# A change to a kernel

A Trainium2 kernel in raw Bass. Each change is traced through the code before it is run; then its result is given, and at the end why.

## The inputs

From the reference program:

~~~python
kernel_name = 'mk_sandwich_d2_jaxref_r8_e8e8c6'
~~~

The reference program's inputs, by name, type and shape:

~~~text
L0_attn_x: float32 [4, 512, 256]
L0_attn_W_in: float32 [1156, 256]
L0_attn_conv_w: float32 [640, 4]
L0_attn_conv_b: float32 [640]
L0_attn_A_log: float32 [4]
L0_attn_dt_bias: float32 [4]
L0_attn_D: float32 [4]
L0_attn_W_out: float32 [256, 512]
L0_ffn_W1: float32 [1024, 256]
L0_ffn_W2: float32 [256, 1024]
L0_ffn_W3: float32 [1024, 256]
L1_attn_memory: float32 [256, 128]
L1_attn_Wq: float32 [1024, 256]
L1_attn_Wk: float32 [1024, 128]
L1_attn_Wv: float32 [1024, 128]
L1_attn_Wo: float32 [256, 1024]
L1_attn_log_beta: float32 [8]
L1_attn_g_state: float32 [256]
L1_attn_b_state: float32 [256]
L1_attn_g_mem: float32 [128]
L1_attn_b_mem: float32 [128]
L1_ffn_ln1_w: float32 [256]
L1_ffn_ln2_w: float32 [256]
L1_ffn_kv_d_w: float32 [256, 64]
L1_ffn_q_d_w: float32 [256, 64]
L1_ffn_k_u_w: float32 [64, 128]
L1_ffn_v_u_w: float32 [64, 256]
L1_ffn_q_u_w: float32 [64, 128]
L1_ffn_rope_k_w: float32 [256, 128]
L1_ffn_rope_q_w: float32 [64, 128]
L1_ffn_o_w: float32 [256, 256]
L1_ffn_sh_gate: float32 [256, 128]
L1_ffn_sh_up: float32 [256, 128]
L1_ffn_sh_down: float32 [128, 256]
L1_ffn_r_gate: float32 [7, 256, 128]
L1_ffn_r_up: float32 [7, 256, 128]
L1_ffn_r_down: float32 [7, 128, 256]
L1_ffn_router_w: float32 [256, 7]
L1_ffn_router_b: float32 [7]
~~~

## The kernel

This version passes the check below. Parts that the changes do not touch are left out, as marked.

~~~python
from contextlib import ExitStack
import itertools
import numpy as np
import concourse.bass as bass
from concourse import mybir
F32 = mybir.dt.float32
BF16 = mybir.dt.bfloat16
ALU = mybir.AluOpType
ACT = mybir.ActivationFunctionType
AX = mybir.AxisListType
P = 128
B, S, D = 4, 512, 256
TPB = S // P
TILES = B * TPB
# ... lines 15 to 22 left out
KN = NMEM // P
# ... lines 24 to 40 left out
def norm_stats(dve, src, stats, mv):
    dve.bn_stats(stats, src)
    dve.drain()
    return dve.bn_aggr(mv, stats)
def load_block(nc, T):
    with nc.Block() as block:
        @block.gpsimd
        def _(pool):
            pool.memset(T["half_neg"][:], -0.5)
            pool.memset(T["eps"][:], EPS)
            pool.memset(T["eps_ssm"][:], EPS_SSM)
def layer0_block(nc, T, dram):
    X, ident, tri, vec, w_in, w_out = (T[n] for n in ("X", "ident", "tri", "vec", "w_in", "w_out"))
# ... lines 54 to 57 left out
    with ExitStack() as ctx:
        def sb(name, shape, dt=F32):
            return ctx.enter_context(nc.sbuf_tensor(name, shape, dt))
        def sem(name):
            sems.append(nc.alloc_semaphore(name=name))
            return sems[-1]
# ... lines 64 to 76 left out
        mv = sb("m_mv", [P, TPB, 2])
        var_eps = sb("m_var_eps", [P, TPB])
        rstd = sb("m_rstd", [P, TPB])
        xn = T["m_xn"]
# ... lines 81 to 112 left out
        omv = sb("m_omv", [P, 2])
        ove = sb("m_ove", [P, 1])
        ors = sb("m_ors", [P, 1])
        onorm = sb("m_onorm", [P, D])
# ... lines 117 to 130 left out
        mv_ready, rstd_ready, xn_ready = sem("m_mv_ready"), sem("m_rstd_ready"), sem("m_xn_ready")
        xnT_in_psum, xnT_ready = sem("m_xnT_in_psum"), sem("m_xnT_ready")
        proj_done, conv_in_ready, conv_ready, silu_ready = (sem("m_" + n) for n in (
            "proj_done", "conv_in_ready", "conv_ready", "silu_ready"))
        dt_done, z_done, z_ready = sem("m_dt_done"), sem("m_z_done"), sem("m_z_ready")
        a_ready, nabs_ready, expn_ready, dA_ready = (sem("m_" + n) for n in (
            "a_ready", "nabs_ready", "expn_ready", "dA_ready"))
        xt_in_psum, xt_ready, bc_in_psum, cb_ready, cs_done, seg_ready, exp_ready = (sem("m_" + n) for n in (
            "xt_in_psum", "xt_ready", "bc_in_psum", "cb_ready", "cs_done", "seg_ready", "exp_ready"))
        xd_ready, xds_ready, W_ready, y_done, st_done, state_ready, yv_ready = (sem("m_" + n) for n in (
            "xd_ready", "xds_ready", "W_ready", "y_done", "st_done", "state_ready", "yv_ready"))
        ms_ready, rms_ready, yz_ready, yzT_in_psum, yzT_ready, o_done, omv_ready, ors_ready, x_ready = (
            sem("m_" + n) for n in ("ms_ready", "rms_ready", "yz_ready", "yzT_in_psum", "yzT_ready", "o_done",
                                    "omv_ready", "ors_ready", "x_ready"))
        fly_ready, had_done, w2h_ready = sem("f_fly_ready"), sem("f_had_done"), sem("f_w2h_ready")
        f_mv_ready, f_rstd_ready, f_xn_ready = sem("f_mv_ready"), sem("f_rstd_ready"), sem("f_xn_ready")
        f_xnT_in_psum, f_xnT_ready = sem("f_xnT_in_psum"), sem("f_xnT_ready")
        gate_done, up_done, gate_ready, hidden_ready = (sem("f_" + n) for n in (
            "gate_done", "up_done", "gate_ready", "hidden_ready"))
        f_o_done, f_omv_ready, f_ors_ready, f_x_ready = (sem("f_" + n) for n in (
            "o_done", "omv_ready", "ors_ready", "x_ready"))
# ... lines 152 to 162 left out
        def _(sp):
            sp.dma_start(X[:, 0:TPB, :], dram["x"][:, 0:TPB, :]).then_inc(T["s_x"], 16)
# ... lines 165 to 168 left out
            sp.dma_start(X[:, TPB:, :], dram["x"][:, TPB:, :]).then_inc(T["s_xs"], 16)
# ... lines 170 to 174 left out
        def _(dve):
            dve.memset(conv_in[:, :, 0:DCONV - 1], 0.0)
            def row_stats(b):
                dve.wait_ge(T["s_x"] if b == 0 else T["s_xs"], 16)
                for t in range(TPB):
                    dve.bn_stats(stats[:, t, :], X[:, b * TPB + t, :])
                dve.drain()
                for t in range(TPB):
                    last = dve.bn_aggr(mv[:, t, :], stats[:, t, :])
                last.then_inc(mv_ready, 1)
            def normed_rows(b):
                dve.wait_ge(rstd_ready, b + 1)
                if b >= 2:
                    dve.wait_ge(f_xnT_in_psum, b - 1)
                for t in range(TPB):
                    last = dve.tensor_scalar(xn[:, t, :], X[:, b * TPB + t, :], mv[:, t, 0:1], rstd[:, t:t + 1],
                                             ALU.subtract, ALU.mult)
                last.then_inc(xn_ready, 1)
            def f_row_stats(f):
                dve.wait_ge(x_ready, at(f, TPB, TPB))
                for t in range(TPB):
                    dve.bn_stats(f_stats[:, t, :], X[:, f * TPB + t, :])
# ... lines 197 to 200 left out
            def f_normed_rows(f):
                dve.wait_ge(f_rstd_ready, f + 1)
                dve.wait_ge(xnT_in_psum, min(f + 2, B))
                for t in range(TPB):
                    last = dve.tensor_scalar(xn[:, t, :], X[:, f * TPB + t, :], f_mv[:, t, 0:1], f_rstd[:, t:t + 1],
                                             ALU.subtract, ALU.mult)
# ... lines 207 to 265 left out
            def f_out(f, t):
# ... lines 267 to 269 left out
                dve.tensor_scalar(f_onorm[:], bank[t % 2][:, 0:D], f_omv[:, t, 0:1], f_ors[:, t:t + 1],
                                  ALU.subtract, ALU.mult)
                dve.drain()
                dve.tensor_tensor(X[:, f * TPB + t, :], X[:, f * TPB + t, :], f_onorm[:], ALU.add).then_inc(f_x_ready, 1)
            def chunk_sums(b, t):
# ... lines 275 to 283 left out
                dve.tensor_reduce(cs_k[:], diag[:], AX.X, ALU.add)
                dve.drain()
                dve.tensor_tensor(seg[:], cs, heads(cs_k[:]), ALU.subtract)
                dve.tensor_tensor(left[:], cs[:, :, P - 1], cs_k[:], ALU.subtract)
# ... lines 288 to 309 left out
            def chunk_stats(b, t):
                dve.wait_ge(o_done, at(b, TPB, t + 1))
                norm_stats(dve, bank[O][:, 0:D], ostats[:], omv[:]).then_inc(omv_ready, 1)
            def chunk_out(b, t):
                dve.wait_ge(ors_ready, at(b, TPB, t + 1))
                dve.tensor_scalar(onorm[:], bank[O][:, 0:D], omv[:, 0:1], ors[:, 0:1], ALU.subtract, ALU.mult)
                dve.drain()
                dve.tensor_tensor(X[:, b * TPB + t, :], X[:, b * TPB + t, :], onorm[:], ALU.add).then_inc(x_ready, 1)
# ... lines 318 to 380 left out
        def _(pool):
            skip_h = col("skip")
            four = lambda ap: ap.rearrange("p (h q) -> p h q", h=NH0)
            def row_rstd(b):
                pool.wait_ge(mv_ready, b + 1)
                pool.tensor_tensor(var_eps[:], mv[:, :, 1], T["eps"][:, 0:TPB], ALU.add)
                pool.drain()
                pool.tensor_tensor(rstd[:], var_eps[:], T["half_neg"][:, 0:TPB], ALU.pow).then_inc(rstd_ready, 1)
            def f_row_rstd(f):
# ... lines 390 to 392 left out
                pool.tensor_tensor(f_rstd[:], f_var_eps[:], T["half_neg"][:, 0:TPB], ALU.pow).then_inc(f_rstd_ready, 1)
# ... lines 394 to 408 left out
            def gate_rms(b, t):
# ... lines 410 to 412 left out
                pool.tensor_tensor(rms[:], ms_eps[:], T["half_neg"][:, 0:1], ALU.pow).then_inc(rms_ready, 1)
            def out_rstd(b, t):
                pool.wait_ge(omv_ready, at(b, TPB, t + 1))
                pool.tensor_tensor(ove[:], omv[:, 1:2], T["eps"][:, 0:1], ALU.add)
                pool.drain()
                pool.tensor_tensor(ors[:], ove[:], T["half_neg"][:, 0:1], ALU.pow).then_inc(ors_ready, 1)
            def f_out_rstd(f, t):
# ... lines 420 to 424 left out
                pool.tensor_tensor(f_ors[:, t:t + 1], f_ove[:, t:t + 1], T["half_neg"][:, 0:1],
                                   ALU.pow).then_inc(f_ors_ready, 1)
# ... lines 427 to 452 left out
            pool.wait_ge(xn_ready, 1)
            src, to, span = T["w2"], T["fly"], 1
            while span < HT:
# ... lines 456 to 458 left out
                last = pool.tensor_tensor(o[:, :, 1, :], a[:, :, 0, :], a[:, :, 1, :], ALU.subtract)
# ... lines 460 to 466 left out
        def _(act):
            act.wait_ge(T["s_small"], 16 * len(LOAD_SMALL))
            act.activation(neg_a[:], col("A_log"), ACT.Exp).then_inc(a_ready, 1)
            def columns(b):
                act.wait_ge(xnT_in_psum, b + 1)
                for k in range(KD):
                    last = act.activation(xnT[:, k, :], bank[CS + k][:], ACT.Copy)
                last.then_inc(xnT_ready, 1)
# ... lines 475 to 584 left out
        def _(pe):
            pe.wait_ge(T["s_small"], 16 * len(LOAD_SMALL))
            def columns(b):
                pe.wait_ge(xn_ready, b + 1)
                for k in range(KD):
                    for t in range(TPB):
                        last = pe.transpose(bank[CS + k][:, t * P:(t + 1) * P], xn[:, t, k * P:(k + 1) * P], ident[:])
                last.then_inc(xnT_in_psum, 1)
            def f_columns(f):
# ... lines 594 to 596 left out
                for k in range(KD):
                    for t in range(TPB):
                        last = pe.transpose(bank[F_GATE + k][:, t * P:(t + 1) * P], xn[:, t, k * P:(k + 1) * P], ident[:])
                last.then_inc(f_xnT_in_psum, 1)
            def project_steps(b):
                pe.wait_ge(xnT_ready, b + 1)
# ... lines 603 to 713 left out
            def chunk_out(b, t):
                pe.wait_ge(yzT_ready, at(b, TPB, t + 1))
                if b or t:
                    pe.wait_ge(x_ready, at(b, TPB, t))
# ... lines 718 to 769 left out
def join_block(nc, T):
    X, ident, vec, w1, w3, fly, G1, G2, G3 = (T[n] for n in ("X", "ident", "vec", "w1", "w3", "fly", "G1", "G2", "G3"))
    memory, wq, wk, wv, wo = (T[n] for n in ("memory", "wq", "wk", "wv", "wo"))
    w2h = T["w2"]
    xn, f_stats, f_mv, f_var_eps, f_rstd, f_xnT, act_gate, half, f_ostats, f_omv, f_ove, f_ors, f_onorm = (T[n] for n in (
# ... lines 775 to 777 left out
    first = (B - 1) * TPB
    with ExitStack() as ctx:
        def sb(name, shape, dt=F32):
            return ctx.enter_context(nc.sbuf_tensor(name, shape, dt))
        def sem(name):
            return ctx.enter_context(nc.semaphore(name))
# ... lines 784 to 786 left out
        mv = sb("w_mv", [P, KN, 2])
        var_eps = sb("w_var_eps", [P, KN])
        rstd = sb("w_rstd", [P, KN])
# ... lines 790 to 796 left out
        mv_ready, rstd_ready, mn_ready, mnT_in_psum, mnT_ready, beta_ready, half_beta, kv_done, kt_ready, vt_ready = (
            sem("w_" + n) for n in ("mv_ready", "rstd_ready", "mn_ready", "mnT_in_psum", "mnT_ready", "beta_ready",
                                    "half_beta", "kv_done", "kt_ready", "vt_ready"))
        g_done, act_out, dve_out = sem("w_g_done"), sem("w_act_out"), sem("w_dve_out")
        f_mv_ready, f_rstd_ready, f_xn_ready, f_xnT_in_psum, f_xnT_ready = (
            sem("j_" + n) for n in ("f_mv_ready", "f_rstd_ready", "f_xn_ready", "f_xnT_in_psum", "f_xnT_ready"))
        gate_done, up_done, gate_ready, hidden_ready, o_done, omv_ready, ors_ready, x_ready = (
            sem("j_" + n) for n in ("gate_done", "up_done", "gate_ready", "hidden_ready", "o_done", "omv_ready", "ors_ready",
                                    "x_ready"))
# ... lines 806 to 814 left out
        def _(dve):
            def f_row_stats():
                for t in range(TPB):
                    dve.bn_stats(f_stats[:, t, :], X[:, first + t, :])
# ... lines 819 to 822 left out
            def f_normed_rows():
                dve.wait_ge(f_rstd_ready, 1)
                for t in range(TPB):
                    last = dve.tensor_scalar(xn[:, t, :], X[:, first + t, :], f_mv[:, t, 0:1], f_rstd[:, t:t + 1],
                                             ALU.subtract, ALU.mult)
                last.then_inc(f_xn_ready, 1)
            def memory_stats():
# ... lines 830 to 833 left out
                for r in range(KN):
                    last = dve.bn_aggr(mv[:, r, :], stats[:, r, :])
                last.then_inc(mv_ready, 1)
            def memory_rows():
                dve.wait_ge(rstd_ready, 1)
                for r in range(KN):
                    last = dve.tensor_scalar(mn[:, r, :], memory[:, r, :], mv[:, r, 0:1], rstd[:, r:r + 1], ALU.subtract,
# ... lines 841 to 858 left out
            def f_out(t):
                dve.wait_ge(ors_ready, t + 1)
                dve.tensor_scalar(f_onorm[:], bank[out_bank(t)][:, 0:D], f_omv[:, t, 0:1], f_ors[:, t:t + 1],
                                  ALU.subtract, ALU.mult)
                dve.drain()
                dve.tensor_tensor(X[:, first + t, :], X[:, first + t, :], f_onorm[:], ALU.add).then_inc(x_ready, 1)
# ... lines 865 to 885 left out
        def _(pool):
            half_neg, eps = T["half_neg"], T["eps"]
# ... lines 888 to 890 left out
            pool.tensor_tensor(f_rstd[:], f_var_eps[:], half_neg[:, 0:TPB], ALU.pow).then_inc(f_rstd_ready, 1)
            pool.wait_ge(mv_ready, 1)
            pool.tensor_tensor(var_eps[:], mv[:, :, 1], eps[:, 0:KN], ALU.add)
            pool.drain()
            pool.tensor_tensor(rstd[:], var_eps[:], half_neg[:, 0:KN], ALU.pow).then_inc(rstd_ready, 1)
            for t in range(TPB):
# ... lines 897 to 899 left out
                pool.tensor_tensor(f_ors[:, t:t + 1], f_ove[:, t:t + 1], half_neg[:, 0:1], ALU.pow).then_inc(ors_ready, 1)
# ... lines 901 to 941 left out
        def _(pe):
# ... lines 943 to 984 left out
            for k in range(KD):
                for t in range(TPB):
                    last = pe.transpose(bank[F_GATE + k][:, t * P:(t + 1) * P], xn[:, t, k * P:(k + 1) * P], ident[:])
# ... lines 988 to 1019 left out
LANES = 4
UNITS = TILES * STEPS
TOP = 8
class Unit:
    def __init__(self, m):
        self.m, self.live = m, 0 <= m < UNITS
        self.lane, self.step = m % LANES, m // LANES % STEPS
        self.tile = m // (LANES * STEPS) * LANES + self.lane
        self.first, self.last = self.step == 0, self.step == STEPS - 1
def memory_block(nc, T, dram):
    X, ident, vec, G1, G2, G3 = (T[n] for n in ("X", "ident", "vec", "G1", "G2", "G3"))
    col = lambda name, k: vec[:, VEC[name][0] + k:VEC[name][0] + k + 1]
    with ExitStack() as ctx:
        def sb(name, shape, dt=F32):
            return ctx.enter_context(nc.sbuf_tensor(name, shape, dt))
        def sem(name):
            return ctx.enter_context(nc.semaphore("r_" + name))
        bank = ctx.enter_context(nc.psum_tensor("r_bank", [P, 8, 512], F32))
        SC, TB, ROWS, OUT = 0, 4, 6, 7
        scores = bank[:, SC:SC + NPAIR, :].rearrange("p b (two n) -> p (b two) n", two=2)
        spare = T["mem_arena"]
        ending = TILES - LANES
        big = NHM * NMEM
        u = [spare[:, l * big:(l + 1) * big].rearrange("p (h n) -> p h n", h=NHM) for l in range(LANES - 1)]
        u.append(sb("r_u", [P, NHM, NMEM])[:])
        wT = sb("r_wT", [P, LANES, NHM, KN, P])
        top = sb("r_top", [P, LANES, NHM, TOP])
        PAD = TOP // 2
        fold = [sb(f"r_fold{i}", [P, LANES, 2 * NHM, PAD + TOP]) for i in range(3)]
        mean8 = sb("r_mean8", [P, LANES, NHM, TOP])
        room = sb("r_room", [P, LANES, NHM, TOP])
        back = sb("r_back", [P, LANES, NHM, TOP])
        neg8 = sb("r_neg8", [P, LANES, NHM])
        inv_k = sb("r_inv_k", [P, NHM, TOP])
        neg_inv_k = sb("r_neg_inv_k", [P, NHM, TOP])
        inv_n = sb("r_inv_n", [P, NHM])
        moments = sb("r_moments", [P, LANES, NHM, 3])
        spread = sb("r_spread", [P, LANES, NHM])
        meansq = sb("r_meansq", [P, LANES, NHM])
        s2 = sb("r_s2", [P, LANES, NHM])
        root = sb("r_root", [P, LANES, NHM])
        inv = sb("r_inv", [P, LANES, NHM])
        shift = sb("r_shift", [P, LANES, NHM])
        stats = sb("r_stats", [P, LANES, 6])
        mv = sb("r_mv", [P, LANES, 2])
        var2 = sb("r_var2", [P, LANES])
        rstd = sb("r_rstd", [P, LANES])
        xn = sb("r_xn", [P, 2, D])
        xnT = sb("r_xnT", [P, 2, KD, P])
        ostats = sb("r_ostats", [P, 6])
        omv = sb("r_omv", [P, 2])
        ove = sb("r_ove", [P, 1])
# ... lines 1072 to 1081 stand in the diff
        clear_ready, troot_ready, back_ready, bound_ready, start_ready = (sem(n) for n in (
            "clear_ready", "troot_ready", "back_ready", "bound_ready", "start_ready"))
        clipped, dve_clipped, moments_ready, inv_ready, s2_ready, root_ready, shift_ready = (
            [sem(f"{n}{k}") for k in range(PASSES)] for n in (
                "clipped", "dve_clipped", "moments_ready", "inv_ready", "s2_ready", "root_ready", "shift_ready"))
        dve_weights, pool_weights, wT_in_psum, wT_ready = (sem(n) for n in (
            "dve_weights", "pool_weights", "wT_in_psum", "wT_ready"))
        out_done, ostats_ready, ors_ready, x_ready = (sem(n) for n in ("out_done", "ostats_ready", "ors_ready", "x_ready"))
        block = ctx.enter_context(nc.Block())
        def out_rows(a):
            return bank[:, ROWS if a.tile > ending and a.tile % 2 else OUT, 0:D]
        def dve_heads(a):
            return tuple(range(NHM)) if a.m == UNITS - 1 else DVE_HEADS
        def pool_heads(a):
            return () if a.m == UNITS - 1 else POOL_HEADS
        def means(a):
            return moments[:, a.lane, :, 1]
        def of_tile(a, per=1, n=1):
            return a.tile * per + n
        def of_unit(a, per=1, n=1):
            return a.m * per + n
        @block.sync
        def _(sp):
            for name in LOAD_MOE:
                sp.dma_start(T[name][:], dram[name]).then_inc(T["s_moe"], 16)
            for name in LOAD_EXP:
                sp.dma_start(T[name][:], dram[name]).then_inc(T["s_exp"], 16)
        @block.vector
        def _(dve):
            def tile_stats(a):
                if not (a.live and a.first):
                    return
# ... lines 1114 to 1127 stand in the diff
                for h in heads:
                    if h % 2 == 0:
                        dve.wait_ge(scores_done, of_unit(a, NPAIR, h // 2 + 1))
                    last = dve.max(top[:, a.lane, h, :], scores[:, h, :])
                    if h == NHM - 1:
                        last.then_inc(top_ready, 1)
            def clear(a):
                if not a.live:
                    return
                dve.wait_ge(room_ready, of_unit(a))
                dve.tensor_scalar(room[:, a.lane], room[:, a.lane], 0.0, None, ALU.max).then_inc(clear_ready, 1)
            def bound(a):
                if not a.live:
                    return
                dve.wait_ge(back_ready, of_unit(a))
                dve.tensor_tensor(back[:, a.lane], back[:, a.lane], fold[0][:, a.lane, 0:NHM, PAD:], ALU.min)
                dve.drain()
                dve.tensor_reduce(neg8[:, a.lane], back[:, a.lane], AX.X, ALU.max, negate=True).then_inc(bound_ready, 1)
            def clip(a, k, *heads):
                if not a.live:
                    return
                dve.wait_ge(shift_ready[k - 1], of_unit(a))
                for h in heads:
                    last = dve.tensor_scalar(u[a.lane][:, h, :], u[a.lane][:, h, :], shift[:, a.lane, h:h + 1], 0.0,
                                             ALU.add, ALU.max)
                    if h % 2:
                        last.then_inc(dve_clipped[k], 1)
            def take_moments(a, k, *pairs):
                if not a.live:
                    return
                for p in pairs:
                    if p in DVE_CLIPS[k]:
                        dve.wait_ge(dve_clipped[k], of_unit(a, len(DVE_CLIPS[k]), DVE_CLIPS[k].index(p) + 1))
                    else:
                        dve.wait_ge(clipped[k], of_unit(a, NPAIR - len(DVE_CLIPS[k]), p + 1 - sum(q < p for q in DVE_CLIPS[k])))
                    last = dve.bn_stats(moments[:, a.lane, 2 * p:2 * p + 2, :].rearrange("p two c -> p (two c)"),
                                        u[a.lane][:, 2 * p:2 * p + 2, :].rearrange("p two n -> p n two"))
                    if p == NPAIR - 1:
                        last.then_inc(moments_ready[k], 1)
            def invert(a, k):
                if not a.live:
                    return
                dve.wait_ge(moments_ready[k], of_unit(a))
                dve.reciprocal(inv[:, a.lane], means(a)).then_inc(inv_ready[k], 1)
            def weights(a, *heads):
                if not a.live:
                    return
                dve.wait_ge(shift_ready[PASSES - 1], of_unit(a))
                for h in heads:
                    dve.tensor_scalar(u[a.lane][:, h, :], u[a.lane][:, h, :], shift[:, a.lane, h:h + 1], 0.0, ALU.add,
                                      ALU.max).then_inc(dve_weights, 1)
            def out_stats(a):
                if not (a.live and a.last):
                    return
                dve.wait_ge(out_done, of_tile(a))
                norm_stats(dve, out_rows(a), ostats[:], omv[:]).then_inc(ostats_ready, 1)
            def out_norm(a):
# ... lines 1185 to 1194 stand in the diff
                dve.drain()
                for t in range(TPB):
                    last = dve.bn_aggr(T["e_mv"][:, t, :], T["e_stats"][:, t, :])
                last.then_inc(T["s_e_stats"], 1)
            def first_batch_rows():
                dve.wait_ge(T["s_e_rms"], 1)
                for t in range(TPB):
                    last = dve.tensor_scalar(T["e_xr"][:, t, :], X[:, t, :], T["e_mv"][:, t, 0:1],
                                             T["e_rms"][:, t:t + 1], ALU.subtract, ALU.mult)
                last.then_inc(T["s_e_xr"], 1)
            for n in range(FIRST_SLOT, LAST_SLOT + 1):
                if n == LAST_SLOT - 3:
                    first_batch_stats()
                if n == LAST_SLOT - 1:
                    first_batch_rows()
                largest(Unit(n - 4), 6, 7)
                take_moments(Unit(n - 5), 1, 0)
# ... lines 1212 to 1218 stand in the diff
                take_moments(Unit(n - 6), 3, 0)
                tile_stats(Unit(n + 4))
                clear(Unit(n - 4))
                weights(Unit(n - 7), 4)
                if n - 7 == UNITS - 1:
                    weights(Unit(n - 7), 5, 6, 7)
                clip(Unit(n - 6), 3, 6)
                take_moments(Unit(n - 6), 3, 1)
                bound(Unit(n - 4))
                clip(Unit(n - 6), 3, 7)
                take_moments(Unit(n - 6), 3, 2, 3)
                out_stats(Unit(n - 8))
                take_moments(Unit(n - 4), 0, 0)
                invert(Unit(n - 6), 3)
                take_moments(Unit(n - 4), 0, 1)
                take_moments(Unit(n - 5), 2, 0)
                out_norm(Unit(n - 8))
                take_moments(Unit(n - 4), 0, 2)
                largest(Unit(n - 3), 0, 1)
                take_moments(Unit(n - 4), 0, 3)
                weights(Unit(n - 6), 0)
                largest(Unit(n - 3), 2, 3)
                take_moments(Unit(n - 5), 2, 1)
                invert(Unit(n - 4), 0)
                take_moments(Unit(n - 5), 2, 2)
                largest(Unit(n - 3), 4)
                take_moments(Unit(n - 5), 2, 3)
                largest(Unit(n - 3), 5)
# ... lines 1247 to 1252 stand in the diff
                pool.memset(inv_k[:, :, k:k + 1], 1.0 / (k + 1))
                pool.memset(neg_inv_k[:, :, k:k + 1], -1.0 / (k + 1))
            for f in fold:
                pool.memset(f[:, :, :, 0:PAD], 0.0)
            pool.drain()
            def tile_rstd(a):
                if not (a.live and a.first):
                    return
                v = var2[:, a.lane:a.lane + 1]
                pool.wait_ge(stats_ready, of_tile(a))
                pool.tensor_tensor(v, mv[:, a.lane, 1:2], one_eps[:], ALU.mult)
# ... lines 1264 to 1270 stand in the diff
                pool.wait_ge(top_ready, of_unit(a))
                pool.tensor_tensor(fold[0][:, a.lane, 0:NHM, PAD:], top[:, a.lane],
                                   top[:, a.lane, :, 0:1].to_broadcast([P, NHM, TOP]), ALU.subtract).then_inc(centred, 1)
            def square(a):
                if not a.live:
                    return
                y = fold[0][:, a.lane, 0:NHM, PAD:]
                pool.wait_ge(centred, of_unit(a))
                pool.tensor_tensor(fold[0][:, a.lane, NHM:, PAD:], y, y, ALU.mult).then_inc(squared, 1)
            def running_sum(a, i):
                if not a.live:
                    return
                src, to, done, made = ((fold[0], fold[1], squared, sum2), (fold[1], fold[2], sum2, sum4),
                                       (fold[2], fold[1], sum4, sum8))[i]
                back_by = 1 << i
                pool.wait_ge(done, of_unit(a))
                pool.tensor_tensor(to[:, a.lane, :, PAD:], src[:, a.lane, :, PAD:],
                                   src[:, a.lane, :, PAD - back_by:PAD + TOP - back_by], ALU.add).then_inc(made, 1)
            def mean_and_gap(a):
                if not a.live:
                    return
                pool.wait_ge(sum8, of_unit(a))
                pool.tensor_tensor(mean8[:, a.lane], fold[1][:, a.lane, 0:NHM, PAD:], inv_k[:], ALU.mult)
                pool.tensor_tensor(room[:, a.lane], fold[1][:, a.lane, NHM:, PAD:], neg_inv_k[:],
                                   ALU.mult).then_inc(mean_ready, 1)
            def mean_square(a):
                if not a.live:
                    return
                pool.wait_ge(mean_ready, of_unit(a))
                pool.tensor_tensor(back[:, a.lane], mean8[:, a.lane], mean8[:, a.lane], ALU.mult).then_inc(msq_ready, 1)
            def add_gap(a):
                if not a.live:
                    return
                pool.wait_ge(msq_ready, of_unit(a))
                pool.tensor_tensor(room[:, a.lane], room[:, a.lane], back[:, a.lane], ALU.add).then_inc(gap_ready, 1)
            def add_room(a):
                if not a.live:
                    return
                pool.wait_ge(gap_ready, of_unit(a))
                pool.tensor_tensor(room[:, a.lane], room[:, a.lane], inv_k[:], ALU.add).then_inc(room_ready, 1)
            def step_back(a):
                if not a.live:
                    return
                pool.wait_ge(troot_ready, of_unit(a))
                pool.tensor_tensor(back[:, a.lane], mean8[:, a.lane], room[:, a.lane], ALU.subtract).then_inc(back_ready, 1)
            def start(a):
                if not a.live:
                    return
                pool.wait_ge(bound_ready, of_unit(a))
                pool.tensor_tensor(shift[:, a.lane], neg8[:, a.lane], top[:, a.lane, :, 0], ALU.subtract).then_inc(start_ready, 1)
            def second_moment(a, k):
                if not a.live:
                    return
                pool.wait_ge(moments_ready[k], of_unit(a))
                pool.tensor_tensor(spread[:, a.lane], moments[:, a.lane, :, 2], inv_n[:], ALU.mult)
                pool.tensor_tensor(meansq[:, a.lane], means(a), means(a), ALU.mult)
                pool.drain()
                pool.tensor_tensor(s2[:, a.lane], spread[:, a.lane], meansq[:, a.lane], ALU.add).then_inc(s2_ready[k], 1)
            def newton(a, k):
                if not a.live:
                    return
                pool.wait_ge(root_ready[k], of_unit(a))
                pool.tensor_tensor(spread[:, a.lane], root[:, a.lane], s2[:, a.lane], ALU.subtract)
                pool.wait_ge(inv_ready[k], of_unit(a))
                pool.drain()
                pool.tensor_tensor(shift[:, a.lane], spread[:, a.lane], inv[:, a.lane], ALU.mult).then_inc(shift_ready[k], 1)
            def weights(a, *heads):
                if not a.live:
                    return
                pool.wait_ge(shift_ready[PASSES - 1], of_unit(a))
                for h in heads:
                    pool.tensor_scalar(u[a.lane][:, h, :], u[a.lane][:, h, :], shift[:, a.lane, h:h + 1], 0.0, ALU.add,
                                       ALU.max).then_inc(pool_weights, 1)
            def out_rstd(a):
                if not (a.live and a.last):
                    return
                pool.wait_ge(ostats_ready, of_tile(a))
# ... lines 1348 to 1353 stand in the diff
                pool.wait_ge(T["s_e_stats"], 1)
                pool.tensor_tensor(var[:], mv[:, :, 1], eps, ALU.add)
                pool.drain()
                pool.tensor_tensor(rstd[:], var[:], half_neg, ALU.pow)
                pool.drain()
                pool.tensor_tensor(var[:], rstd[:], rstd[:], ALU.mult)
                pool.drain()
                pool.tensor_tensor(var[:], var[:], mv[:, :, 1], ALU.mult)
                pool.drain()
                pool.tensor_tensor(var[:], var[:], eps, ALU.add)
                pool.drain()
                pool.tensor_tensor(rms[:], var[:], half_neg, ALU.pow)
                pool.drain()
                pool.tensor_tensor(rms[:], rms[:], rstd[:], ALU.mult).then_inc(T["s_e_rms"], 1)
            for n in range(FIRST_SLOT, LAST_SLOT + 1):
                if n == LAST_SLOT - 3:
                    first_batch_norms()
                add_room(Unit(n - 3))
                second_moment(Unit(n - 4), 1)
                step_back(Unit(n - 3))
                newton(Unit(n - 4), 1)
# ... lines 1375 to 1380 stand in the diff
                    weights(Unit(n - 5), 5)
                second_moment(Unit(n - 3), 0)
                if n - 5 != UNITS - 1:
                    weights(Unit(n - 5), 6)
# ... lines 1385 to 1390 stand in the diff
                running_sum(Unit(n - 2), 0)
                running_sum(Unit(n - 2), 1)
                newton(Unit(n - 4), 2)
                running_sum(Unit(n - 2), 2)
                mean_and_gap(Unit(n - 2))
                mean_square(Unit(n - 2))
                add_gap(Unit(n - 2))
        @block.scalar
        def _(act):
            def tile_columns(a):
                if not (a.live and a.first):
                    return
                act.wait_ge(xnT_in_psum, of_tile(a))
                if a.tile >= 2:
                    before = Unit(a.m - 2 if a.tile % LANES >= 2 else a.m - 2 - LANES * (STEPS - 1))
                    act.wait_ge(scores_done, of_unit(before, NPAIR, NPAIR))
                for i in range(KD):
                    last = act.activation(xnT[:, a.tile % 2, i, :], bank[:, ROWS, i * P:(i + 1) * P], ACT.Identity,
                                          scale=col("g_state", i), bias=col("b_state", i))
                last.then_inc(xnT_ready, 1)
            def bound_root(a):
                if not a.live:
                    return
                act.wait_ge(clear_ready, of_unit(a))
                act.activation(room[:, a.lane], room[:, a.lane], ACT.Sqrt).then_inc(troot_ready, 1)
            def clip(a, k, *heads):
                if not a.live:
                    return
                if k:
                    act.wait_ge(shift_ready[k - 1], of_unit(a))
                else:
                    act.wait_ge(start_ready, of_unit(a))
                for h in heads:
                    last = act.activation(u[a.lane][:, h, :], u[a.lane][:, h, :] if k else scores[:, h, :], ACT.Relu,
                                          bias=shift[:, a.lane, h:h + 1])
                    if h % 2:
                        last.then_inc(clipped[k], 1)
            def newton_root(a, k):
                if not a.live:
                    return
                act.wait_ge(s2_ready[k], of_unit(a))
                act.activation(root[:, a.lane], s2[:, a.lane], ACT.Sqrt, scale=1.0 / NMEM).then_inc(root_ready[k], 1)
            def columns(a, *pairs):
                if not a.live:
                    return
                if a.first and a.tile >= LANES and 0 in pairs:
                    act.wait_ge(out_done, of_tile(a) - LANES)
# ... lines 1438 to 1463 left out
        def _(pe):
            def tile_transpose(a):
                if not (a.live and a.first):
                    return
                pe.wait_ge(xn_ready, of_tile(a))
                if a.tile:
                    pe.wait_ge(xnT_ready, a.tile)
                for i in range(KD):
                    last = pe.transpose(bank[:, ROWS, i * P:(i + 1) * P], xn[:, a.tile % 2, i * P:(i + 1) * P], ident[:])
                last.then_inc(xnT_in_psum, 1)
            def score(a, *pairs):
                if not a.live:
                    return
                for p in pairs:
                    if a.first:
                        pe.wait_ge(xnT_ready, of_tile(a))
                    else:
                        pe.wait_ge(wT_ready, of_unit(Unit(a.m - LANES), NPAIR, p + 1))
                    if a.m:
                        pe.wait_ge(clipped[0], of_unit(Unit(a.m - 1), NPAIR, p + 1))
                    for h in (2 * p, 2 * p + 1):
                        for i in range(2):
                            lhs = xnT[:, a.tile % 2, i, :] if a.first else wT[:, a.lane, h, i, :]
                            last = pe.matmul(scores[:, h, :], lhs, (G1 if a.first else G2)[:, h, i, :], start=i == 0, stop=i == 1)
                    last.then_inc(scores_done, 1)
            def transpose(a, *pairs):
                if not a.live:
# ... lines 1491 to 1505 left out
            def output(a, *pairs):
                if not (a.live and a.last):
                    return
                for p in pairs:
                    pe.wait_ge(wT_ready, of_unit(a, NPAIR, p + 1))
                    if p == 0 and a.tile == ending + 1:
                        pe.wait_ge(xnT_ready, TILES)
                    elif p == 0 and a.tile > ending:
                        pe.wait_ge(x_ready, a.tile - 1)
                    elif p == 0 and a.tile:
                        pe.wait_ge(x_ready, a.tile)
                    for i in range(4):
                        h, piece = 2 * p + i // KN, i % KN
                        last = pe.matmul(out_rows(a), wT[:, a.lane, h, piece, :], G3[:, h, piece, :],
# ... lines 1520 to 1531 left out
def experts_block(nc, T, out):
    X, ident, vec = T["X"], T["ident"], T["vec"]
    kvq_d, k_pe, q_pe, rk_pe, halves = (T[n] for n in ("kvq_d", "k_pe", "q_pe", "rk_pe", "halves"))
    cos_t, sin_t, v_u, o_w = (T[n] for n in ("cos_t", "sin_t", "v_u", "o_w"))
    router, before = T["router"], T["before"]
# ... lines 1537 to 1575 left out
    with ExitStack() as ctx:
        def sb(name, shape, dt=F32):
            return ctx.enter_context(nc.sbuf_tensor(name, shape, dt))
        def sem(name):
            return ctx.enter_context(nc.semaphore(name))
# ... lines 1581 to 1583 left out
        stats, mv, rstd, var, rms, xr = (T["e_" + n] for n in ("stats", "mv", "rstd", "var", "rms", "xr"))
        ostats = sb("e_ostats", [P, TPB, 6])
        omv = sb("e_omv", [P, TPB, 2])
# ... lines 1587 to 1632 left out
        R = {n: sem("e_" + n) for n in names}
# ... lines 1634 to 1649 left out
        def _(dve):
            dve.wait_ge(T["s_moe"], 16 * len(LOAD_MOE))
            def row_stats(b):
                for t in range(TPB):
                    dve.bn_stats(stats[:, t, :], X[:, b * TPB + t, :])
                dve.drain()
                for t in range(TPB):
                    last = dve.bn_aggr(mv[:, t, :], stats[:, t, :])
                last.then_inc(R["stats"], 1)
            def rms_rows(b):
# ... lines 1660 to 1664 left out
                for t in range(TPB):
                    last = dve.tensor_scalar(xr[:, t, :], X[:, b * TPB + t, :], mv[:, t, 0:1], rms[:, t:t + 1],
                                             ALU.subtract, ALU.mult)
                last.then_inc(R["xr"], 1)
            def normed_rows(b):
                for t in range(TPB):
                    dve.tensor_scalar(x0[:, t, :], X[:, b * TPB + t, :], mv[:, t, 0:1], rstd[:, t:t + 1], ALU.subtract,
# ... lines 1672 to 1709 left out
            def choose(b):
# ... lines 1711 to 1725 left out
                dve.tensor_reduce(rank[:], above[:], AX.X, ALU.add)
# ... lines 1727 to 1729 left out
                dve.tensor_reduce(wsum[:], w[:], AX.X, ALU.add)
# ... lines 1731 to 1751 left out
            def out_stats(b):
# ... lines 1753 to 1756 left out
                for t in range(TPB):
                    last = dve.bn_aggr(omv[:, t, :], ostats[:, t, :])
                last.then_inc(R["ostats"], 1)
            def out_rows(b):
                dve.wait_ge(R["orstd"], b + 1)
                rows_b = h_rows[b % 2]
                for t in range(TPB):
                    dve.tensor_scalar(rows_b[:, t, :], rows_b[:, t, :], omv[:, t, 0:1], orstd[:, t:t + 1], ALU.subtract,
                                      ALU.mult)
                dve.drain()
                for t in range(TPB):
                    last = dve.tensor_tensor(X[:, b * TPB + t, :], X[:, b * TPB + t, :], rows_b[:, t, :], ALU.add)
                last.then_inc(R["x_out"], 1)
# ... lines 1770 to 1790 left out
            def overlap(b):
                a, work = b + 1, b >= 0
                for g in range(NG):
# ... lines 1794 to 1817 left out
                    if work and b and g == 2:
                        out_rows(b - 1)
# ... lines 1820 to 1831 left out
            def experts(b):
                for e in range(NEXP):
# ... lines 1834 to 1841 left out
                    if e == 1:
                        out_rows(b - 1)
# ... lines 1844 to 1851 left out
            out_rows(B - 1)
        @block.sync
        def _(sp):
            x_dram = out.rearrange("b (t p) d -> p b t d", p=P)
            for b in range(B):
                sp.wait_ge(R["x_out"], b + 1)
                sp.dma_start(x_dram[:, b], X[:, b * TPB:(b + 1) * TPB, :]).then_inc(T["s_out"], 16)
        @block.gpsimd
        def _(pool):
            eps, half_neg = T["eps"][:, 0:TPB], T["half_neg"][:, 0:TPB]
            def first_norms(b):
                pool.wait_ge(R["stats"], b)
                pool.tensor_tensor(var[:], mv[:, :, 1], eps, ALU.add)
                pool.drain()
                pool.tensor_tensor(rstd[:], var[:], half_neg, ALU.pow)
                pool.drain()
                pool.tensor_tensor(var[:], rstd[:], rstd[:], ALU.mult)
                pool.drain()
                pool.tensor_tensor(var[:], var[:], mv[:, :, 1], ALU.mult)
# ... lines 1871 to 1873 left out
                pool.tensor_tensor(rms[:], var[:], half_neg, ALU.pow)
                pool.drain()
                pool.tensor_tensor(rms[:], rms[:], rstd[:], ALU.mult).then_inc(R["rms"], 1)
# ... lines 1877 to 1884 left out
            def inner_norm(b):
# ... lines 1886 to 1888 left out
                pool.tensor_tensor(r3[:], var[:], half_neg, ALU.pow).then_inc(R["r3"], 1)
                pool.drain()
            def out_norm(b):
                pool.wait_ge(R["ostats"], b + 1)
                pool.tensor_tensor(var[:], omv[:, :, 1], eps, ALU.add)
                pool.drain()
                pool.tensor_tensor(orstd[:], var[:], half_neg, ALU.pow).then_inc(R["orstd"], 1)
# ... lines 1896 to 2049 left out
        def _(pe):
# ... lines 2051 to 2055 left out
            def to_columns(first):
                for k in range(KD):
                    for t in range(TPB):
                        last = pe.transpose(bank[first + k][:, t * P:(t + 1) * P], xr[:, t, k * P:(k + 1) * P], ident[:])
# ... lines 2060 to 2297 left out
def program(nc, dram, shapes, out, upto=4):
    T = {}
# ... lines 2300 to 2302 left out
    with ExitStack() as keep:
        for name in ("s_x", "s_xs", "s_small", "s_ssm", "s_ffn", "s_mem", "s_moe", "s_exp", "s_out"):
            T[name] = keep.enter_context(nc.semaphore(name))
        T["X"] = keep.enter_context(nc.sbuf_tensor("X", [P, TILES, D], F32))
        for name in ("s_e_stats", "s_e_rms", "s_e_xr"):
            T[name] = keep.enter_context(nc.semaphore(name))
        for name in ("half_neg", "eps", "eps_ssm"):
# ... lines 2310 to 2318 left out
        with ExitStack() as layer0:
            place(layer0, LOAD_FFN)
            T["fly"] = layer0.enter_context(nc.sbuf_tensor("fly", [P, HT, D], F32))
# ... lines 2322 to 2343 left out
        with nc.Block() as block:
            @block.sync
            def _(sp):
                if upto < 4:
                    for b in range(B):
                        sp.dma_start(out.rearrange("b (t p) d -> p b t d", p=P)[:, b],
                                     T["X"][:, b * TPB:(b + 1) * TPB, :]).then_inc(T["s_out"], 16)
# ... lines 2351 to 2379 left out
    before = np.zeros((P, NR, NEXP), f)
# ... lines 2381 to 2386 left out
def lay_out(i):
# ... lines 2388 to 2420 left out
    def pack(w, first):
        o = np.zeros((w.shape[0], NHA, HDA), np.float32)
        o[:, :, first:first + rd] = w.reshape(w.shape[0], NHA, rd)
# ... lines 2424 to 2459 left out
~~~

## The check

Each version is built for the chip and then run in the instruction-level simulator with its race detector on. The run must end, and the outputs must be finite and agree with the reference within bounds. A version can fail by a data race, a semaphore race, a deadlock, NaN or inf, wrong values, a read of memory that it has not written, or a refusal by the build. The simulator fills memory that was never written with NaN and refuses most reads of bytes that still belong to an earlier tile.

## Change 1, to the kernel above

~~~diff
--- before.py
+++ after.py
@@ -1072,10 +1072,12 @@
         ors = sb("r_ors", [P, 1])
         onorm = sb("r_onorm", [P, D])
         one_eps = sb("r_one_eps", [P, 1])
+        minus_one = sb("r_minus_one", [P, 1])
+        off = sb("r_off", [P, LANES])
         eps_sq = sb("r_eps_sq", [P, 1])
         ready = sem("ready")
-        stats_ready, rstd_ready, xn_ready, xnT_in_psum, xnT_ready = (sem(n) for n in (
-            "stats_ready", "rstd_ready", "xn_ready", "xnT_in_psum", "xnT_ready"))
+        stats_ready, xn_ready, xnT_in_psum, xnT_ready, onorm_ready = (sem(n) for n in (
+            "stats_ready", "xn_ready", "xnT_in_psum", "xnT_ready", "onorm_ready"))
         scores_done, top_ready, centred, squared, sum2, sum4, sum8, mean_ready, msq_ready, gap_ready, room_ready = (
             sem(n) for n in ("scores_done", "top_ready", "centred", "squared", "sum2", "sum4", "sum8", "mean_ready",
                              "msq_ready", "gap_ready", "room_ready"))
@@ -1114,14 +1116,6 @@
                 dve.bn_stats(stats[:, a.lane, :], X[:, a.tile, :])
                 dve.drain()
                 dve.bn_aggr(mv[:, a.lane, :], stats[:, a.lane, :]).then_inc(stats_ready, 1)
-            def tile_rows(a):
-                if not (a.live and a.first):
-                    return
-                dve.wait_ge(rstd_ready, of_tile(a))
-                if a.tile >= 2:
-                    dve.wait_ge(xnT_in_psum, a.tile - 1)
-                dve.tensor_scalar(xn[:, a.tile % 2, :], X[:, a.tile, :], mv[:, a.lane, 0:1], rstd[:, a.lane:a.lane + 1],
-                                  ALU.subtract, ALU.mult).then_inc(xn_ready, 1)
             def largest(a, *heads):
                 if not a.live:
                     return
@@ -1185,10 +1179,16 @@
                 if not (a.live and a.last):
                     return
                 dve.wait_ge(ors_ready, of_tile(a))
-                dve.tensor_scalar(onorm[:], out_rows(a), omv[:, 0:1], ors[:, 0:1], ALU.subtract, ALU.mult)
+                if 0 < a.tile <= ending:
+                    dve.wait_ge(x_ready, a.tile)
+                last = dve.tensor_scalar(onorm[:], out_rows(a), omv[:, 0:1], ors[:, 0:1], ALU.subtract, ALU.mult)
+                if a.tile < ending:
+                    last.then_inc(onorm_ready, 1)
+                    return
                 dve.drain()
                 dve.tensor_tensor(X[:, a.tile, :], X[:, a.tile, :], onorm[:], ALU.add).then_inc(x_ready, 1)
             def first_batch_stats():
+                dve.wait_ge(x_ready, TPB)
                 dve.drain()
                 for t in range(TPB):
                     dve.bn_stats(T["e_stats"][:, t, :], X[:, t, :])
@@ -1212,7 +1212,6 @@
                 invert(Unit(n - 6), 2)
                 take_moments(Unit(n - 5), 1, 1, 2)
                 weights(Unit(n - 7), 1, 2)
-                tile_rows(Unit(n - 2))
                 take_moments(Unit(n - 5), 1, 3)
                 invert(Unit(n - 5), 1)
                 weights(Unit(n - 7), 3)
@@ -1247,6 +1246,7 @@
         @block.gpsimd
         def _(pool):
             pool.memset(one_eps[:], 1.0 + EPS)
+            pool.memset(minus_one[:], -1.0)
             pool.memset(eps_sq[:], EPS * EPS)
             pool.memset(inv_n[:], 1.0 / NMEM)
             for k in range(TOP):
@@ -1264,7 +1264,18 @@
                 pool.drain()
                 pool.tensor_tensor(v, v, eps_sq[:], ALU.add)
                 pool.drain()
-                pool.tensor_tensor(rstd[:, a.lane:a.lane + 1], v, T["half_neg"][:, 0:1], ALU.pow).then_inc(rstd_ready, 1)
+                pool.tensor_tensor(off[:, a.lane:a.lane + 1], mv[:, a.lane, 0:1], minus_one[:], ALU.mult)
+                pool.tensor_tensor(rstd[:, a.lane:a.lane + 1], v, T["half_neg"][:, 0:1], ALU.pow)
+            def tile_rows(a):
+                if not (a.live and a.first):
+                    return
+                o, r = off[:, a.lane:a.lane + 1], rstd[:, a.lane:a.lane + 1]
+                pool.drain()
+                pool.tensor_tensor(o, o, r, ALU.mult)
+                if a.tile >= 2:
+                    pool.wait_ge(xnT_in_psum, a.tile - 1)
+                pool.drain()
+                pool.tensor_scalar(xn[:, a.tile % 2, :], X[:, a.tile, :], r, o, ALU.mult, ALU.add).then_inc(xn_ready, 1)
             def centre(a):
                 if not a.live:
                     return
@@ -1348,6 +1359,11 @@
                 pool.tensor_tensor(ove[:], omv[:, 1:2], T["eps"][:, 0:1], ALU.add)
                 pool.drain()
                 pool.tensor_tensor(ors[:], ove[:], T["half_neg"][:, 0:1], ALU.pow).then_inc(ors_ready, 1)
+            def add_rows(a):
+                if not (a.live and a.last and a.tile < ending):
+                    return
+                pool.wait_ge(onorm_ready, of_tile(a))
+                pool.tensor_tensor(X[:, a.tile, :], X[:, a.tile, :], onorm[:], ALU.add).then_inc(x_ready, 1)
             def first_batch_norms():
                 var, rstd, rms, mv = (T["e_" + n] for n in ("var", "rstd", "rms", "mv"))
                 eps, half_neg = T["eps"][:, 0:TPB], T["half_neg"][:, 0:TPB]
@@ -1375,6 +1391,7 @@
                 start(Unit(n - 3))
                 second_moment(Unit(n - 5), 3)
                 tile_rstd(Unit(n + 3))
+                tile_rows(Unit(n + 3))
                 out_rstd(Unit(n - 7))
                 newton(Unit(n - 5), 3)
                 if n - 5 != UNITS - 1:
@@ -1385,6 +1402,7 @@
                 newton(Unit(n - 3), 0)
                 if n - 5 != UNITS - 1:
                     weights(Unit(n - 5), 7)
+                add_rows(Unit(n - 7))
                 second_moment(Unit(n - 4), 2)
                 centre(Unit(n - 2))
                 square(Unit(n - 2))
~~~

### Trace

1. The diff, hunk by hunk.
- Tiles: adds `minus_one` [P,1] and `off` [P,LANES]. Semaphore `rstd_ready` goes, `onorm_ready` comes.
- DVE `tile_rows` is removed, with its waits on `rstd_ready` and `xnT_in_psum`.
- DVE `out_norm`: new wait on `x_ready`; for tiles below `ending` it increments `onorm_ready` and leaves the add to another engine. `first_batch_stats` gains a wait of `x_ready` at TPB.
- The DVE loop loses `tile_rows(Unit(n - 2))`.
- Pool: memset of `minus_one`; `tile_rstd` writes `off`; new `tile_rows` writes `xn`; new `add_rows` writes `X` and increments `x_ready`.
- The pool loop gains `tile_rows(Unit(n + 3))` after `tile_rstd(Unit(n + 3))`, and `add_rows(Unit(n - 7))` after `newton(Unit(n - 3), 0)`.

2. New operands. `minus_one` is written before the `pool.drain()` that follows the fold memsets. `off` is written in `tile_rstd`, drained, multiplied in place by `rstd`, drained again, then used as a [P,1] scalar. All are fp32 in SBUF, so GpSimd, which the Trainium skill bars from PSUM, touches none here. `onorm` is SBUF as well; the PSUM read of `out_rows(a)` stays on DVE. The arithmetic x·r + (−mean·r) equals the old (x − mean)·r. The two new tiles hold 20 bytes per partition. Legal.

3. Do two engines incrementing `x_ready` race? LANES is 4 and TILES is 16, so `ending` is 12. Tiles 0 to 11 are incremented by the pool, 12 to 15 by DVE. At tile 12 DVE runs `dve.wait_ge(x_ready, a.tile)` with 12, so its first increment, to 13, follows all pool increments. PE for tile 14 waits on 13, which is tile 12's. The wait of 4 in `first_batch_stats` covers tiles 0 to 3. Closed by the wait at tile 12.

4. Is `onorm` overwritten while the pool reads it? For tile t in 1..12, DVE waits for `x_ready` ≥ t, the end of the pool add for tile t−1. `mv` of a lane is next written a whole group later; DVE has by then waited on `scores_done` of the earlier tile, which follows `xnT_ready`, `xnT_in_psum` and the pool's `xn_ready`. No race there.

5. Does `add_rows` stall? Pool slot m+7 runs `out_rstd(m)`, then the newton steps, then `add_rows(m)`. DVE reaches `out_norm(m)` in slot m+8, needing only `ors_ready` and the previous add, both earlier on the pool. The DVE–pool pair closes. Whether PE's `output` could block scores that the pool's `newton` needs depends on PE's loop, in lines left out.

6. Now `tile_rows` on the pool. The old call was unit n−2 in DVE slot n; the new one is unit n+3 in pool slot n. It contains `pool.wait_ge(xnT_in_psum, a.tile - 1)` for tiles from 2 on, so it waits for PE's transpose of tile t−2. Question: can PE reach that transpose while the pool stands in this slot?

7. First trips. Tile 2 (unit 2, pool slot −1) waits for value 1, tile 0's transpose; that needs `xn_ready` 1 from pool slot −3. No earlier unit is live. Tile 3 (unit 3, slot 0) waits for 2, tile 1's transpose, which needs `xn_ready` 2 and `xnT_ready` 1. At most score(0) can stand before it on PE, and score(0) has no clip wait because `a.m` is 0. Both pass.

8. Next group. Write S for STEPS, whose value is in a left-out line; `G1` versus `G2` needs at least 2. Tiles 4 to 7 start at units 4S to 4S+3. Tile 4 waits for 3 and tile 5 for 4: tiles 2 and 3 of the previous group, whose transposes need nothing from these slots. Tile 6 is unit 4S+2, so pool slot 4S−1; it waits for `xnT_in_psum` ≥ 5, the transpose of tile 4, unit 4S.

9. Where does that transpose sit in PE's queue? The PE loop is partly left out and the diff does not touch it, but the passing version fixes a bound. There, `tile_transpose` of unit 4S waits for `xn_ready` 5, given by DVE `tile_rows(Unit(n - 2))` at n = 4S+2. That slot begins with `largest(Unit(n - 4), 6, 7)`, unit 4S−2, whose wait on `scores_done` is 4(4S−2)+4, so all pairs of unit 4S−2 had to be scored. Since a PE wait holds the queue behind it, these scores must be issued before the transpose, or the passing version would itself hang.

10. What do those scores need? `score` for unit 4S−2, pair 3, waits `clipped[0]` of unit 4S−3, pair 3. Count 4 per unit shows that ACT's `clip(a, 0, ...)` gives them all, and it waits `start_ready` of unit 4S−3. That comes from pool `start(Unit(n - 3))` at n = 4S.

11. Close the loop. In pool slot 4S−1, `start` has run only for unit 4S−4. The pool then stops in `tile_rows` for tile 6. It waits on PE's tile-4 transpose, behind score(4S−2, pair 3), behind ACT's clip of unit 4S−3, behind `start` in pool slot 4S, which follows the blocked instruction. With S = 3: slot 11 waits for 5; `start(9)` is in slot 12; PE stands at score(10). A cycle, independent of timing. The fact that `xn_ready` now comes earlier does not help, since PE is blocked before reaching the transpose.

12. Does anything supply the count otherwise? `xnT_in_psum` is incremented only by `tile_transpose`, one per tile in the printed code, and four arrive from the first group. The fifth is tile 4's. The wait of 5 cannot be met by another.

13. Weighing. Operands, `x_ready` ownership and `onorm` reuse close. The cycle of steps 8 to 12 is met on every schedule, at the seventh tile, before any output. The forecast is a hang in which the pool waits on the tensor engine and the tensor engine, through ACT, waits on the pool.

Verdict before the run: it deadlocks (chance of passing: 6 in 100).

### Result

The version deadlocked.

~~~text
DeadlockException: Deadlock detected!
simulate(): machine quiescent with 53 timeline(s) still parked — deadlock:
  core 0 I-11235: parked on SemWait { wait: SyncWait { sync_type: semaphore, id: 150, ant_name: Some("r_s2_ready0"), wait_mode: sem_ge_imm, wait_value: Some(9), wait_reg: None }, receive_overhead_ns: 8 }
  core 0 I-14141: parked on SemWait { wait: SyncWait { sync_type: semaphore, id: 162, ant_name: Some("r_dve_weights"), wait_mode: sem_ge_imm, wait_value: Some(32), wait_reg: None }, receive_overhead_ns: 29 }
[cut]
~~~

## Trying a fix

Steps 8 to 11 found it. `r_s2_ready0` at 9 needs `second_moment(Unit(8), 0)`, behind slot 11's `tile_rows(Unit(n + 3))`; `r_dve_weights` at 32 is likely PE held before score(10). The rest is cut. A call after `centre(Unit(n - 2))` has the older transpose guaranteed.

~~~diff
--- before.py
+++ after.py
@@ -1392,5 +1392,4 @@
                 second_moment(Unit(n - 5), 3)
                 tile_rstd(Unit(n + 3))
-                tile_rows(Unit(n + 3))
                 out_rstd(Unit(n - 7))
                 newton(Unit(n - 5), 3)
@@ -1406,4 +1405,5 @@
                 second_moment(Unit(n - 4), 2)
                 centre(Unit(n - 2))
+                tile_rows(Unit(n))
                 square(Unit(n - 2))
                 running_sum(Unit(n - 2), 0)
~~~

`centre` waits for unit n-2's scores, which follow its tile transpose, so the pool's `xnT_in_psum` wait is met. Everything the pool needs up to there came before the removed DVE `tile_rows(Unit(n - 2))` of the same unit, so `xn_ready` closes too. `off` and `rstd` are kept per lane until a later group, and space is unchanged. The remaining risk is `add_rows`, behind `newton(Unit(n - 3), 0)`, against PE's `x_ready` wait in left-out loop lines. Chance of passing: 82 in 100.

The patched version passed the check.

The pass bears out the forecast: the cycle is gone, and `add_rows`, left behind `newton(Unit(n - 3), 0)`, caused no deadlock in this check; the version was not run on a chip. Both edits form one move, which cures the fault. It gives up the three-slot lead of `tile_rows`; the rows stay on the pool. That PE is the waiter of `r_dve_weights` was a guess at left-out lines.

## Why change 1 failed

GpSimd executes its queue in order, so a wait in it also holds back every later signal of that queue. The rule is in the code: in-order queues and semaphore waits.

Before the change the wait on `xnT_in_psum` stood in DVE's queue, two units behind the slot number. For tile 6 that was DVE slot 4S+4. The `start` of unit 4S−3, which the tile-4 transpose depends on, needs DVE's `bound` of slot 4S+1, which comes earlier in that queue, and on Pool no such wait stood before it.

No timing breaks the cycle, so a chip would hang too (not run).

The trace in hindsight. The forecast was right, by the real cause. Steps 8 to 11 decided it; one detail of step 11, where PE stands, stays in doubt.

Step 11 took S = 3 as an example; the parked wait for 9 fits it, since 4S−1 = 11 is the slot that gives it. Step 7's "At most score(0) can stand before it on PE" rests on the left-out PE loop; the parked wait only shows that the pool passed the early call of slot 10, and so those of slots −1 and 0.

Step 5 left PE's `output` open; the patched version keeps `add_rows` after `newton(Unit(n - 3), 0)`, so that doubt is settled for this check.

The `r_dve_weights` wait has its waiter in left-out lines. The printed DVE calls give five heads per unit, so 32 is head 1 of unit 6, whose shift comes from `newton(Unit(n - 5), 3)` in pool slot 11, also behind the blocked call. If PE is that waiter, it may have stood there and not at score(10), as step 11 has it; the cycle then closes through DVE.

To carry over. When work with a back-pressure wait moves to another engine's queue, or to an earlier slot of its own, trace what the awaited engine has queued before the increment, and whether any of it needs an instruction later in the moved-to queue.
